# A change to a kernel

A Trainium2 kernel in Tile for eight cores. Each change is traced through the code before it is run; then its result is given, and at the end why.

## The inputs

From the reference program:

~~~python
kernel_name = 'mk_decoder_preln_d1_seqx_r4_385c3f'
~~~

The reference program's inputs, by name, type and shape, before any split over the cores:

~~~text
x: bfloat16 [8, 256, 512]
ctx_2048: bfloat16 [8, 256, 512]
L0_attn_Wq: bfloat16 [512, 512]
L0_attn_bq: bfloat16 [512]
L0_attn_Wk: bfloat16 [512, 512]
L0_attn_bk: bfloat16 [512]
L0_attn_Wv: bfloat16 [512, 512]
L0_attn_bv: bfloat16 [512]
L0_attn_Wo: bfloat16 [512, 512]
L0_attn_bo: bfloat16 [512]
L0_xattn_ssm_kernel: bfloat16 [32, 512]
L0_xattn_D: bfloat16 [32]
L0_ffn_w_router: bfloat16 [8, 512]
L0_ffn_w1: bfloat16 [8, 352, 512]
L0_ffn_w2: bfloat16 [8, 512, 352]
L0_ffn_w3: bfloat16 [8, 352, 512]
~~~

## The kernel

This version passes the check below.

~~~python
import math
import ml_dtypes
import numpy as np
import concourse.bass as bass
from concourse import mybir
from concourse.kernels.custom_comms.mesh import tile_mesh_allgather_device
from concourse.libnrt import ArmIdentity, PhysicalAddress, get_dma_mask_from_physical
BF = mybir.dt.bfloat16
F32 = mybir.dt.float32
ALU = mybir.AluOpType
ACT = mybir.ActivationFunctionType
AX = mybir.AxisListType
H, D, E = 16, 32, 512
NX, FE = 8, 352
CAP = 64
OFF = [0, 8, 15, 21, 26, 30, 33, 35, 36]
def input_shard_spec():
    batch = (("core_a", "core_b", "hbm"), None, None)
    return {"x": batch, "ctx_2048": batch}
def _slopes():
    start = 2 ** (-(2 ** -(math.log2(H) - 3)))
    return [start * start**i for i in range(H)]
def _aug_rows():
    bf = ml_dtypes.bfloat16
    a = np.zeros((128, 4, 2, 128), np.float32)
    sl = np.asarray(_slopes(), np.float32)
    for g in range(4):
        for c in range(4):
            a[32 * g + c, c] = 1.0
            a[32 * g + 4 + c, c] = 1.0
            rest = (sl[4 * c + g] * np.arange(256, dtype=np.float32)).reshape(2, 128)
            for r in range(3):
                term = rest.astype(bf).astype(np.float32)
                a[32 * g + 8 + r, c] = term
                rest = rest - term
    return a.astype(bf)
def kernel(tc, ins, outs):
    nc = tc.nc
    out = outs[0]
    slopes = _slopes()
    from contextlib import ExitStack
    with ExitStack() as es:
        cst = es.enter_context(tc.tile_pool(name="cst", bufs=1))
        wts = es.enter_context(tc.tile_pool(name="wts", bufs=1))
        big = es.enter_context(tc.tile_pool(name="big", bufs=1))
        wk = es.enter_context(tc.tile_pool(name="wk", bufs=2))
        sm = es.enter_context(tc.tile_pool(name="sm", bufs=4))
        dr = es.enter_context(tc.tile_pool(name="dr", bufs=1, space=bass.MemoryType.DRAM))
        pp = es.enter_context(tc.tile_pool(name="pp", bufs=7, space=bass.MemoryType.PSUM))
        es.enter_context(tc.manual_schedule())
        def ps(shape=(128, 512), dt=F32, tag="ps"):
            return pp.tile(list(shape), dt, tag=tag, name=tag, bufs={"ps": 6, "acc": 2}[tag])
        xin = big.tile([128, 2, E], BF, name="xin", tag="xin")
        nc.sync.dma_start(out=xin[:, 0, :], in_=ins["x"][0, 0:128, :])
        nc.scalar.dma_start(out=xin[:, 1, :], in_=ins["x"][0, 128:256, :])
        wqkvo = {}
        def load_w(n):
            w = wts.tile([128, 4, E], BF, name=n, tag=n)
            nc.sync.dma_start_transpose(out=w[:], in_=ins["L0_attn_" + n][:, :])
            wqkvo[n] = w
        kern = big.tile([32, 640], BF, name="kern")
        dcol = big.tile([32, 1], BF, name="dcol")
        brow = cst.tile([1, 2, E], BF, name="brow")
        bqk8 = cst.tile([8, 128], BF, name="bqk8")
        wrow = cst.tile([8, E], BF, name="wrow")
        aug_d = nc.inline_tensor(_aug_rows(), name="aug_rows")
        aug = cst.tile([128, 4, 2, 128], BF, name="aug")
        load_w("Wq")
        for i, n in enumerate(("bq", "bk")):
            nc.scalar.dma_start(out=bqk8[4 * i : 4 * i + 4, :], in_=ins["L0_attn_" + n][:].rearrange("(c p) -> c p", p=128))
        nc.scalar.dma_start(out=kern[:, 128:640], in_=ins["L0_xattn_ssm_kernel"][:, :])
        nc.scalar.dma_start(out=dcol[:], in_=ins["L0_xattn_D"][:].rearrange("(h o) -> h o", o=1))
        load_w("Wk")
        ctxT = big.tile([128, 4, 256], BF, name="ctxT")
        nc.sync.dma_start_transpose(out=ctxT[:], in_=ins["ctx_2048"][0])
        load_w("Wv")
        for i, n in enumerate(("bv", "bo")):
            nc.sync.dma_start(out=brow[0:1, i, :], in_=ins["L0_attn_" + n][:].rearrange("(o e) -> o e", o=1))
        nc.sync.dma_start(out=aug[:], in_=aug_d[:, :, :, :])
        nc.sync.dma_start(out=wrow[:], in_=ins["L0_ffn_w_router"][:, :])
        dist = cst.tile([128, 384], F32, name="dist")
        nc.gpsimd.iota(dist[:, 0:128], pattern=[[1, 128]], base=0, channel_multiplier=0,
                       allow_small_or_imprecise_dtypes=True)
        nc.gpsimd.iota(dist[:, 128:384], pattern=[[1, 256]], base=0, channel_multiplier=0,
                       allow_small_or_imprecise_dtypes=True)
        nc.gpsimd.affine_select(out=dist[:, 0:128], in_=dist[:, 0:128], pattern=[[-1, 128]], compare_op=ALU.is_ge,
                                fill=-1e30, base=0, channel_multiplier=1)
        nc.gpsimd.affine_select(out=dist[:, 128:384], in_=dist[:, 128:384], pattern=[[-1, 256]], compare_op=ALU.is_ge,
                                fill=-1e30, base=128, channel_multiplier=1)
        ident = cst.tile([128, 128], BF, name="ident")
        nc.gpsimd.memset(ident[:], 1.0)
        nc.gpsimd.affine_select(out=ident[:], in_=ident[:], pattern=[[-1, 128]], compare_op=ALU.is_equal,
                                fill=0.0, base=0, channel_multiplier=1)
        flip = cst.tile([128, 128], BF, name="flip")
        nc.gpsimd.memset(flip[:], 1.0)
        nc.gpsimd.affine_select(out=flip[:], in_=flip[:], pattern=[[1, 128]], compare_op=ALU.is_equal,
                                fill=0.0, base=-127, channel_multiplier=1)
        cmask = cst.tile([128, 1, 128], BF, name="cmask")
        nc.gpsimd.memset(cmask[:], 0.0)
        before = cst.tile([128, 128], BF, name="before")
        slots = cst.tile([128, NX, CAP], BF, name="slots")
        onec = cst.tile([128, 128], BF, name="onec")
        zeros = cst.tile([128, 512], BF, name="zeros")
        nc.vector.memset(zeros[:], 0.0)
        mhalf = cst.tile([128, 1], F32, name="mhalf")
        nc.vector.memset(mhalf[:], -0.5)
        ones = cst.tile([1, 128], BF, name="ones")
        nc.vector.memset(ones[:], 1.0)
        mm = big.tile([128, 2, 4, 32], BF, name="mm")
        nc.vector.memset(mm[:], 0.0)
        nc.vector.memset(mm[:, :, :, 8:11], 1.0)
        nc.vector.memset(kern[:, 0:128], 0.0)
        bias = big.tile([128, H, 384], F32, name="bias", tag="bias")
        def bias_rows(h0, h1):
            for h in range(h0, h1):
                nc.vector.tensor_scalar(bias[:, h, :], dist[:], float(slopes[h]), None, ALU.mult)
        junk_bank = ps(tag="acc")
        def fill(n):
            p = junk_bank
            for _ in range(n):
                nc.tensor.matmul(p[:], lhsT=zeros[:, 0:128], rhs=zeros[:], start=True, stop=True)
        class LN:
            def __init__(self, src, name, dst=None):
                self.src = src
                self.st = sm.tile([128, 6], F32, name="st", tag="st")
                self.mv = sm.tile([128, 2], F32, name="mv", tag="mv")
                self.ve = sm.tile([128, 1], F32, name="ve", tag="ve")
                self.rs = sm.tile([128, 1], F32, name="rs", tag="rs")
                self.y = wk.tile([128, E], BF, name=name, tag="lnout", bufs=2)[:] if dst is None else dst
            def stats(self):
                nc.vector.bn_stats(self.st[:], self.src)
                nc.vector.bn_aggr(self.mv[:], self.st[:])
                nc.vector.tensor_scalar(self.ve[:], self.mv[:, 1:2], 1e-5, None, ALU.add)
                nc.gpsimd.tensor_tensor(self.rs[:], self.ve[:], mhalf[:], ALU.pow)
                return self
            def apply(self):
                nc.vector.tensor_scalar(self.y, self.src, self.mv[:, 0:1], self.rs[:], ALU.subtract, ALU.mult)
                return self
            def transposed(self, dst):
                p = ps((128, 4, 128), BF)
                for c in range(4):
                    nc.tensor.transpose(p[:, c, :], self.y[:, c * 128 : (c + 1) * 128], ident[:])
                nc.scalar.copy(dst, p[:])
        xnT = big.tile([128, 4, 256], BF, name="xnT", tag="xnT")
        bias_rows(0, 2)
        fill(9)
        l0 = LN(xin[:, 0, :], "xn")
        l1 = LN(xin[:, 1, :], "xn")
        l0.stats()
        l1.stats()
        l0.apply()
        l1.apply()
        nc.gpsimd.affine_select(out=cmask[:, 0, :], in_=cmask[:, 0, :], pattern=[[1, 128]], compare_op=ALU.is_ge,
                                fill=-1e30, base=0, channel_multiplier=-1)
        va = big.tile([128, 2, H, 33], BF, name="va")
        nc.gpsimd.memset(va[:, :, :, 32:33], 1.0)
        nc.gpsimd.memset(before[:], 1.0)
        nc.gpsimd.affine_select(out=before[:], in_=before[:], pattern=[[1, 128]], compare_op=ALU.is_gt,
                                fill=0.0, base=0, channel_multiplier=-1)
        nc.gpsimd.iota(slots[:], pattern=[[0, NX], [1, CAP]], base=-128, channel_multiplier=0,
                       allow_small_or_imprecise_dtypes=True)
        nc.gpsimd.memset(onec[:], 1.0)
        permute = cst.tile([128, 128], BF, name="permute")
        nc.gpsimd.tensor_copy(permute[:].rearrange("p (j h) -> p j h", j=8), ident[:].rearrange("p (h j) -> p j h", j=8))
        l0.transposed(xnT[:, :, 0:128])
        l1.transposed(xnT[:, :, 128:256])
        scale = 1.0 / math.sqrt(D)
        bqkT = cst.tile([128, 8], F32, name="bqkT")
        p = ps((128, 8), BF)
        nc.tensor.transpose(p[:], bqk8[:], ident[0:8, 0:8])
        nc.vector.tensor_scalar(bqkT[:, 0:4], p[:, 0:4], scale, None, ALU.mult)
        nc.vector.tensor_copy(bqkT[:, 4:8], p[:, 4:8])
        nc.vector.tensor_add(kern[:, 128:129], kern[:, 128:129], dcol[:])
        kscr = dr.tile([32, 640], BF, name="kscr")
        nc.sync.dma_start(out=kscr[:, :], in_=kern[:])
        load_w("Wo")
        toep = big.tile([128, 16, 576], BF, name="toep", tag="toep")
        for p0 in (0, 8):
            for a in range(2):
                src = kscr[2 * p0 + a : 2 * p0 + a + 1, 1:513]
                src = bass.AP(tensor=src.tensor, offset=src.offset, ap=[[1, 64], [1280, 8], [1, 576]])
                nc.sync.dma_start(out=toep[64 * a : 64 * a + 64, p0 : p0 + 8, :], in_=src)
        wq, wkk, wv, wo = (wqkvo[n] for n in ("Wq", "Wk", "Wv", "Wo"))
        w13, w2c, w2pad = {}, {}, []
        def load_w13(e0):
            if e0 == 6:
                v = big.tile([128, 2, 4, 2 * FE], BF, name="w13_6")[:]
            else:
                v = wts.tile([128, 2, 4, 2 * FE], BF, name=f"w13_{e0}")[:]
            for a, n in enumerate(("L0_ffn_w1", "L0_ffn_w3")):
                nc.sync.dma_start_transpose(out=v[:, a], in_=ins[n][e0 : e0 + 2].rearrange("e f h -> (e f) h"))
            for e in (e0, e0 + 1):
                w13[e] = [v[:, a, :, (e - e0) * FE : (e - e0 + 1) * FE] for a in range(2)]
        def load_w2(e0, n):
            v = wts.tile([128, 3, n, E], BF, name=f"w2_{e0}")[:]
            rows = ins["L0_ffn_w2"][e0 : e0 + n].rearrange("e h f -> (e h) f")
            flat = v.rearrange("p a e f -> p a (e f)")
            nc.sync.dma_start_transpose(out=flat[:, 0:2], in_=rows[:, 0:256])
            nc.sync.dma_start_transpose(out=flat[:, 2:3], in_=rows[:, 224:352])
            for e in range(e0, e0 + n):
                w2c[e] = v[:, :, e - e0, :]
        def zero_pad(e0, n):
            for e in range(e0, e0 + n):
                nc.gpsimd.memset(w2c[e][0:32, 2, :], 0.0)
        load_w13(0)
        load_w2(0, 4)
        load_w13(2)
        load_w13(4)
        load_w2(4, 2)
        bias_rows(2, 12)
        for h in range(12, 16):
            nc.gpsimd.tensor_scalar(bias[:, h, :], dist[:], float(slopes[h]), None, ALU.mult)
        qT = big.tile([128, 4, 256], BF, name="qT")
        kT = big.tile([128, 4, 256], BF, name="kT")
        def project(w, c, p):
            for k in range(4):
                nc.tensor.matmul(p[:, c % 2, :], lhsT=w[:, k, c * 128 : (c + 1) * 128], rhs=xnT[:, k, :],
                                 start=(k == 0), stop=(k == 3), skip_group_check=True)
        kT2 = big.tile([128, 8, 8, 16], BF, name="kT2", tag="kT2")
        kv = big.tile([128, 8, 36, 16], BF, name="kv")
        y = big.tile([128, 4, 36, 32], BF, name="y")
        def flips():
            src = ctxT[:].rearrange("p l (h a i) -> p l h a i", a=2, i=8)
            for half in range(2):
                p = ps((128, 4, 16, 8))
                for a in range(2):
                    nc.tensor.matmul(p[64 * a : 64 * a + 64], lhsT=flip[:, 64 - 64 * half : 128 - 64 * half],
                                     rhs=src[:, :, :, a, :], start=True, stop=True, skip_group_check=True)
                for l in range(4):
                    nc.scalar.copy(kT2[:, 2 * l + half].rearrange("p i h -> p h i"), p[:, l])
        for c2 in range(2):
            p = ps((128, 2, 256))
            for c in (2 * c2, 2 * c2 + 1):
                project(wq, c, p)
            for c in (2 * c2, 2 * c2 + 1):
                nc.scalar.activation(qT[:, c, :], p[:, c % 2, :], ACT.Identity, bias=bqkT[:, c : c + 1], scale=scale)
        p = ps((128, 2, 256))
        project(wkk, 0, p)
        project(wkk, 1, p)
        nc.vector.tensor_tensor(kT[:, 0:2, :], p[:], bqkT[:, 4:6].rearrange("p (c o) -> p c o", o=1)
                                .to_broadcast([128, 2, 256]), ALU.add)
        flips()
        p = ps((128, 2, 256))
        project(wkk, 2, p)
        mneg = big.tile([128, 2, 4, 4], F32, name="mneg")
        mT = big.tile([128, 256], BF, name="mT")
        PT = big.tile([128, 3, 4, 4, 128], BF, name="PT", tag="PT")
        rm = {}
        def rm_mm0(c0, g0):
            if c0 == 0:
                rm[0, g0] = [ps((128, 4, 128)) for _ in range(2)]
            for c in (c0, c0 + 1):
                for g in (g0, g0 + 1):
                    r = slice(32 * g, 32 * g + 32)
                    nc.tensor.matmul(rm[0, g0][g - g0][:, c, :], lhsT=qT[r, c, 0:128], rhs=kT[r, c, 0:128],
                                     start=True, stop=True, skip_group_check=True)
        def rm_mm1(c0, g0):
            tiles = rm[1, c0, g0] = [ps((128, 2, 256)) for _ in range(2)]
            for cc in range(2):
                for g in (g0, g0 + 1):
                    r = slice(32 * g, 32 * g + 32)
                    nc.tensor.matmul(tiles[g - g0][:, cc, :], lhsT=qT[r, c0 + cc, 128:256], rhs=kT[r, c0 + cc, :],
                                     start=True, stop=True, skip_group_check=True)
        def rm_dve(t, c0, g0):
            nk = 128 * (t + 1)
            tiles = rm.pop((1, c0, g0)) if t else rm[0, g0]
            for g in (g0, g0 + 1):
                for cc in range(2):
                    h = 4 * (c0 + cc) + g
                    junk = wk.tile([128, 256], BF, name="junk")
                    nc.vector.tensor_tensor_reduce(
                        out=junk[:, 0:nk], in0=tiles[g - g0][:, c0 + cc if t == 0 else cc, :],
                        in1=bias[:, h, 0:128] if t == 0 else bias[:, h, 128:384],
                        scale=-1.0, scalar=3.0e38, op0=ALU.add, op1=ALU.min,
                        accum_out=mneg[:, t, g, c0 + cc : c0 + cc + 1])
        def max_split(t):
            nc.vector.tensor_copy(mm[:, t, :, 0:4], mneg[:, t])
            nc.vector.tensor_tensor(mm[:, t, :, 4:8], mneg[:, t], mm[:, t, :, 0:4], ALU.subtract)
        def max_rows(t):
            p = ps((128, 128), BF)
            nc.tensor.transpose(p[:], mm[:, t].rearrange("p g r -> p (g r)"), ident[:])
            nc.scalar.copy(mT[:, t * 128 : t * 128 + 128], p[:])
        sc = {}
        def scores(t, kt, g0):
            qs = slice(t * 128, t * 128 + 128)
            tiles = {g: ps((128, 4, 128)) for g in (g0, g0 + 1)}
            if kt == t:
                for g in tiles:
                    nc.tensor.matmul(tiles[g][:], lhsT=ident[:], rhs=cmask[:].to_broadcast([128, 4, 128]),
                                     start=True, stop=False, skip_group_check=True)
            for c in range(4):
                for g in tiles:
                    r = slice(32 * g, 32 * g + 32)
                    nc.tensor.matmul(tiles[g][:, c, :], lhsT=kT[r, c, kt * 128 : kt * 128 + 128],
                                     rhs=qT[r, c, qs], start=(kt != t and c == 0), stop=False, skip_group_check=True)
            sc[t, kt, g0] = tiles
        def expo_mm(t, kt, g0):
            qs = slice(t * 128, t * 128 + 128)
            tiles = sc[t, kt, g0]
            for c in range(4):
                for g in tiles:
                    r = slice(32 * g, 32 * g + 32)
                    nc.tensor.matmul(tiles[g][:, c, :], lhsT=aug[r, c, kt, :],
                                     rhs=mT[r, qs], start=False, stop=True, skip_group_check=True)
        def expo_act(t, kt, g):
            nc.scalar.activation(PT[:, t + kt, g], sc[t, kt, g & 2][g][:], ACT.Exp)
        def expo(t, kt, g0):
            expo_mm(t, kt, g0)
            expo_act(t, kt, g0)
            expo_act(t, kt, g0 + 1)
            sc.pop((t, kt, g0))
        def v_begin(t):
            p = ps(tag="acc" if t == 0 else "ps")
            nc.tensor.matmul(p[:], lhsT=ones[:], rhs=brow[0:1, 0, :], start=True, stop=False, skip_group_check=True)
            v_some(p, t, 0, 2)
            return p
        def v_some(p, t, k0, k1):
            for k in range(k0, k1):
                nc.tensor.matmul(p[:], lhsT=xnT[:, k, t * 128 : (t + 1) * 128], rhs=wv[:, k, :],
                                 start=False, stop=(k == 3), skip_group_check=True)
        def v_end(p, t):
            v_some(p, t, 2, 4)
            nc.scalar.copy(va[:, t, :, 0:32], p[:].rearrange("p (h d) -> p h d", d=32))
        pv, oo = {}, {}
        def pv_mm(t):
            for hb in range(2):
                p = pv[t, hb] = ps((128, 8, 33))
                for hh in range(8):
                    h = 8 * hb + hh
                    c, g = h // 4, h % 4
                    for kt in range(t + 1):
                        nc.tensor.matmul(p[:, hh, :], lhsT=PT[:, t + kt, g, c, :], rhs=va[:, kt, h, :],
                                         start=(kt == 0), stop=(kt == t), skip_group_check=True)
        def pv_norm(t):
            o = oo[t] = wk.tile([128, E], BF, name="o")
            for hb in range(2):
                p = pv.pop((t, hb))
                rc = sm.tile([128, 8, 1], F32, name="rc", tag="rc")
                nc.vector.reciprocal(rc[:], p[:, :, 32:33])
                nc.vector.tensor_tensor(o[:, hb * 256 : (hb + 1) * 256].rearrange("p (h d) -> p h d", d=32),
                                        p[:, :, 0:32], rc[:].to_broadcast([128, 8, 32]), ALU.mult)
        def attn_tr(t):
            o = oo.pop(t)
            pT = ps((128, 4, 128), BF)
            for c in range(4):
                nc.tensor.transpose(pT[:, c, :], o[:, c * 128 : (c + 1) * 128], ident[:])
            oT = oo[t] = wk.tile([128, 4, 128], BF, name="oT")
            nc.scalar.copy(oT[:].rearrange("p c (j h) -> p c h j", j=8), pT[:].rearrange("p c (h j) -> p c h j", j=8))
        acc = {}
        def attn_pre(t):
            acc[t] = ps(tag="acc")
            nc.tensor.matmul(acc[t][:], lhsT=permute[:], rhs=xin[:, t, :], start=True, stop=False, skip_group_check=True)
            nc.tensor.matmul(acc[t][:], lhsT=ones[:], rhs=brow[0:1, 1, :], start=False, stop=False,
                             skip_group_check=True)
        def attn_wo(t):
            oT = oo.pop(t)
            for c in range(4):
                nc.tensor.matmul(acc[t][:], lhsT=oT[:, c, :], rhs=wo[:, c, :], start=False, stop=(c == 3),
                                 skip_group_check=True)
        def pairs(engine, i):
            n = 8 - i
            engine.tensor_tensor(kv[:, :, OFF[i] : OFF[i + 1], :], kT2[:, :, i:8, :],
                                 kT2[:, :, i : i + 1, :].to_broadcast([128, 8, n, 16]), ALU.mult)
        def conv(p0, n, defer=False):
            tiles = [ps((128, 3, 4, 36)) for _ in range(2)]
            for hh in range(n):
                for d in range(-1, 7):
                    ob0 = (d + 1) // 2
                    for a in range(2):
                        r = slice(64 * a, 64 * a + 64)
                        nc.tensor.matmul(
                            tiles[a][:, hh, ob0:4, :],
                            lhsT=toep[r, p0 + hh, (d + 1) * 64 : (d + 1) * 64 + 128],
                            rhs=kv[r, 2 * ob0 - d : 7 - d : 2, :, p0 + hh],
                            start=(d == -1),
                            stop=(d == 6),
                            skip_group_check=True,
                        )
            def evac():
                for a in range(2):
                    dst = y[:].rearrange("p l r (h a) -> p a h l r", a=2)[:, a, p0 : p0 + n]
                    nc.scalar.copy(dst, tiles[a][:, 0:n])
            return evac if defer else evac()
        xn3T = big.tile([128, 4, 256], BF, name="xn3T", tag="xnT")
        wrt = cst.tile([128, 4, NX], BF, name="wrt")
        q2s = {}
        def router_weights():
            p = ps((128, 4, NX), BF)
            for c in range(4):
                nc.tensor.transpose(p[:, c, :], wrow[:, c * 128 : (c + 1) * 128], ident[0:8, 0:8])
            nc.scalar.copy(wrt[:], p[:])
        def q_t(ln, t):
            q2 = q2s[t] = wk.tile([128, 4, 8, 16], BF, name="q2")
            ln.transposed(q2[:].rearrange("p l i h -> p l (i h)"))
        def gate(t, i):
            P, q2 = Pb[:, t], q2s[t]
            hs = slice(16 * t, 16 * t + 16)
            n = 8 - i
            nc.vector.tensor_tensor(P[:, :, i, i:8, :], y[:, :, OFF[i] : OFF[i + 1], hs],
                                    q2[:, :, i : i + 1, :].to_broadcast([128, 4, n, 16]), ALU.mult)
            if i < 7:
                nc.vector.tensor_tensor(P[:, :, i + 1 : 8, i, :], y[:, :, OFF[i] + 1 : OFF[i + 1], hs],
                                        q2[:, :, i + 1 : 8, :], ALU.mult)
        def gate_sum(t, r):
            for l in range(4):
                nc.tensor.matmul(acc[t][:, l * 128 : (l + 1) * 128], lhsT=Pb[:, t, l, r].rearrange("p j h -> p (j h)"),
                                 rhs=ident[:], start=False, stop=(r == 7), skip_group_check=True)
        xn3 = big.tile([128, 2, E], BF, name="xn3")
        posm = big.tile([128, 2, NX, 1], BF, name="posm")
        cw = big.tile([128, 2, NX, 1], BF, name="cw")
        sel = big.tile([128, 2, NX], BF, name="sel")
        lg = big.tile([128, 2, NX], F32, name="lg")
        m8 = big.tile([128, 2, 8], F32, name="m8")
        count = big.tile([128, 1], F32, name="count")
        counts8 = big.tile([128, 8, 1], F32, name="counts8")
        counti = big.tile([128, 1], mybir.dt.int32, name="counti")
        def choose(t):
            pl = ps((128, NX))
            for c in range(4):
                nc.tensor.matmul(pl[:], lhsT=xn3T[:, c, t * 128 : t * 128 + 128], rhs=wrt[:, c, :],
                                 start=(c == 0), stop=(c == 3))
            nc.vector.max(m8[:, t], pl[:])
            nc.vector.tensor_scalar(sel[:, t], pl[:], m8[:, t, 1:2], None, ALU.is_ge)
            nc.vector.tensor_copy(lg[:, t], pl[:])
        def rank(t):
            p = ps((128, NX))
            nc.tensor.matmul(p[:], lhsT=before[:], rhs=sel[:, t], start=True, stop=True)
            nc.vector.scalar_tensor_tensor(posm[:, t, :, 0], sel[:, t], -128.0, p[:], ALU.mult, ALU.add)
        def one_hot(t, base):
            d = wk.tile([128, NX, CAP], BF, name="d")
            key = posm[:, t]
            if base:
                key = sm.tile([128, NX, 1], BF, name="key", tag="key")
                nc.vector.tensor_scalar(key[:], posm[:, t], float(-base), None, ALU.add)
                key = key[:]
            nc.vector.tensor_tensor(d[:], slots[:], key.to_broadcast([128, NX, CAP]), ALU.is_equal)
            return d
        def mix(t):
            df = sm.tile([128, 1], F32, name="df", tag="df")
            nc.vector.tensor_tensor(df[:], m8[:, t, 0:1], m8[:, t, 1:2], ALU.subtract)
            th = sm.tile([128, 1], F32, name="th", tag="th")
            nc.scalar.activation(th[:], df[:], ACT.Tanh, scale=0.5)
            return th
        def mix_rows(t, th):
            eq = sm.tile([128, NX], F32, name="eq", tag="eq")
            nc.vector.tensor_scalar(eq[:], lg[:, t], m8[:, t, 0:1], None, ALU.is_ge)
            wlo = sm.tile([128, 1], F32, name="wlo", tag="wlo")
            nc.vector.tensor_scalar(wlo[:], th[:], -0.5, 0.5, ALU.mult, ALU.add)
            mk = sm.tile([128, NX], F32, name="mk", tag="mk")
            nc.vector.tensor_scalar(mk[:], sel[:, t], wlo[:], None, ALU.mult)
            nc.vector.scalar_tensor_tensor(cw[:, t, :, 0], eq[:], th[:], mk[:], ALU.mult, ALU.add)
        def gather(t, d, tag, between=None):
            xg = wts.tile([128, 4, NX, CAP], BF, name="xg", tag=tag)
            for c in range(4):
                p = ps((128, NX, CAP))
                nc.tensor.matmul(p[:], lhsT=xn3[:, t, c * 128 : (c + 1) * 128], rhs=d[:], start=True, stop=True)
                (nc.vector.tensor_copy if c % 2 else nc.scalar.copy)(xg[:, c], p[:])
                if c == 1 and between is not None:
                    between()
            return xg
        def back_dve(t, d):
            dw = wk.tile([128, NX, CAP], BF, name="dw")
            nc.vector.tensor_tensor(dw[:], d[:], cw[:, t].to_broadcast([128, NX, CAP]), ALU.mult)
            return dw
        def back_pe(dw):
            p = ps((128, 4, 128), BF)
            for q in range(4):
                nc.tensor.transpose(p[:, q, :], dw[:, 2 * q : 2 * q + 2, :].rearrange("p e s -> p (e s)"), ident[:])
            wt = wk.tile([128, 4, 128], BF, name="wt")
            nc.scalar.copy(wt[:], p[:])
            return wt
        fin = big.tile([128, 2, E], BF, name="fin", tag="xin")
        def gates_mm(xg, q):
            hh = []
            for a in range(2):
                p = ps((128, FE))
                for k in range(4):
                    for e in range(2):
                        nc.tensor.matmul(p[CAP * e : CAP * e + CAP], lhsT=xg[:, k, 2 * q + e, :],
                                         rhs=w13[2 * q + e][a][:, k, :],
                                         start=(k == 0), stop=(k == 3), skip_group_check=True)
                hh.append(p)
            s = wk.tile([128, FE], BF, name="s")
            nc.scalar.activation(s[:], hh[0][:], ACT.Silu)
            return s, hh[1]
        def gates_dve(sh):
            gw = wk.tile([128, FE], BF, name="gw")
            nc.vector.tensor_tensor(gw[:], sh[0][:], sh[1][:], ALU.mult)
            return gw
        def hidden_t(gw):
            p = ps((128, 3, 128), BF)
            for j, f0 in enumerate((0, 128, 224)):
                nc.tensor.transpose(p[:, j, :], gw[:, f0 : f0 + 128], ident[:])
            gT = wk.tile([128, 3, 128], BF, name="gT", bufs=3)
            nc.scalar.copy(gT[:], p[:])
            return gT
        yb_of = []
        def down(t, q, gw):
            p = ps()
            for j in range(3):
                for e in range(2):
                    nc.tensor.matmul(p[CAP * e : CAP * e + CAP], lhsT=gw[:, j, CAP * e : CAP * e + CAP], rhs=w2c[2 * q + e][:, j, :],
                                     start=(j == 0), stop=(j == 2), skip_group_check=True)
            nc.scalar.copy(yb_of[0][:, t, q, :], p[:])
        def down_half(t, q, gw, c):
            p = ps((128, 256))
            for j in range(3):
                for e in range(2):
                    nc.tensor.matmul(p[CAP * e : CAP * e + CAP], lhsT=gw[:, j, CAP * e : CAP * e + CAP],
                                     rhs=w2c[2 * q + e][:, j, c : c + 256],
                                     start=(j == 0), stop=(j == 2), skip_group_check=True)
            (nc.vector.tensor_copy if c else nc.scalar.copy)(yb_of[0][:, t, q, c : c + 256], p[:])
        def combine_half(t, wt, c):
            for q in range(4):
                nc.tensor.matmul(acc[t][:, c : c + 256], lhsT=wt[:, q, :], rhs=yb_of[0][:, t, q, c : c + 256],
                                 start=False, stop=(q == 3), skip_group_check=True)
            (nc.vector.tensor_copy if c else nc.scalar.copy)(fin[:, t, c : c + 256], acc[t][:, c : c + 256])
        def combine(t, wt):
            for q in range(4):
                nc.tensor.matmul(acc[t][:], lhsT=wt[:, q, :], rhs=yb_of[0][:, t, q, :],
                                 start=False, stop=(q == 3), skip_group_check=True)
        def finish(t):
            nc.scalar.copy(fin[:, t, :], acc[t][:])
        def max_count():
            p = ps((128, 2, NX))
            for t in range(2):
                nc.tensor.matmul(p[:, t, :], lhsT=onec[:], rhs=sel[:, t], start=True, stop=True, skip_group_check=True)
            nc.vector.reduce_max(count[:], p[:].rearrange("p t e -> p (t e)"), axis=AX.X)
            with tc.collective(replica_groups=[list(range(8))], shared_outs=[counts8[:]], sems=1) as cc:
                cc.remote_dma_broadcast_einops(counts8[:], count[:], remote_sem=cc.sems[0],
                                               repeat="R p f -> S p R f")
                cc.wait_inc(cc.sems[0], 16, acquire=[counts8[:]])
        def chip_count():
            nc.vector.reduce_max(counti[:], counts8[:].rearrange("p r o -> p (r o)"), axis=AX.X)
        load_w13(6)
        load_w2(6, 2)
        rm_mm0(0, 0)
        rm_mm0(0, 2)
        project(wkk, 3, p)
        for c in (2, 3):
            nc.scalar.activation(kT[:, c, :], p[:, c % 2, :], ACT.Identity, bias=bqkT[:, 4 + c : 5 + c])
        rm_dve(0, 0, 0)
        rm_dve(0, 0, 2)
        v0 = v_begin(0)
        rm_mm0(2, 0)
        rm_mm0(2, 2)
        rm_dve(0, 2, 0)
        rm_dve(0, 2, 2)
        rm.pop((0, 0)), rm.pop((0, 2))
        max_split(0)
        for i in range(1, 8):
            pairs(nc.gpsimd, i)
        rm_mm1(0, 0)
        rm_dve(1, 0, 0)
        v_end(v0, 0)
        scores(0, 0, 0)
        rm_mm1(0, 2)
        max_rows(0)
        rm_dve(1, 0, 2)
        fill(1)
        expo(0, 0, 0)
        scores(0, 0, 2)
        expo(0, 0, 2)
        rm_mm1(2, 0)
        rm_dve(1, 2, 0)
        pairs(nc.vector, 0)
        attn_pre(0)
        attn_pre(1)
        pv_mm(0)
        pv_norm(0)
        rm_mm1(2, 2)
        rm_dve(1, 2, 2)
        max_split(1)
        v_end(v_begin(1), 1)
        Pb = big.tile([128, 2, 4, 8, 8, 16], BF, name="P", tag="bias")
        attn_tr(0)
        conv(0, 2)
        attn_wo(0)
        max_rows(1)
        a0 = LN(acc[0][:], "qn").stats()
        scores(1, 1, 0)
        expo(1, 1, 0)
        conv(2, 3)
        a0.apply()
        conv(5, 3)
        q_t(a0, 0)
        scores(1, 1, 2)
        expo(1, 1, 2)
        for i in range(8):
            gate(0, i)
        scores(1, 0, 0)
        expo(1, 0, 0)
        conv(8, 1)
        for r in range(3):
            gate_sum(0, r)
        scores(1, 0, 2)
        expo(1, 0, 2)
        pre = cst.tile([1, 1], BF, name="pre")
        nc.scalar.activation(pre[:], PT[0:1, 1, 3, 3, 127:128], ACT.Silu)
        for r in range(3, 8):
            gate_sum(0, r)
        b0 = LN(acc[0][:], "xn3", xn3[:, 0, :]).stats()
        pv_mm(1)
        yb_of.append(big.tile([128, 2, 4, E], BF, name="yb", tag="PT"))
        evac9 = conv(9, 2, defer=True)
        pv_norm(1)
        b0.apply()
        attn_tr(1)
        evac9()
        router_weights()
        evac11 = conv(11, 1, defer=True)
        b0.transposed(xn3T[:, :, 0:128])
        zero_pad(0, 4)
        evac11()
        attn_wo(1)
        choose(0)
        a1 = LN(acc[1][:], "qn").stats()
        conv(12, 1)
        rank(0)
        th0 = mix(0)
        conv(13, 3)
        d0 = one_hot(0, 0)
        a1.apply()
        xg0 = gather(0, d0, "Wq")
        q_t(a1, 1)
        h00 = gates_mm(xg0, 0)
        for i in range(4):
            gate(1, i)
        h01 = gates_mm(xg0, 1)
        g00 = gates_dve(h00)
        for r in range(4):
            gate_sum(1, r)
        for i in range(4, 8):
            gate(1, i)
        t00 = hidden_t(g00)
        for r in range(4, 8):
            gate_sum(1, r)
        g01 = gates_dve(h01)
        b1 = LN(acc[1][:], "xn3", xn3[:, 1, :]).stats()
        down(0, 0, t00)
        h02 = gates_mm(xg0, 2)
        b1.apply()
        t01 = hidden_t(g01)
        g02 = gates_dve(h02)
        b1.transposed(xn3T[:, :, 128:256])
        down(0, 1, t01)
        t02 = hidden_t(g02)
        choose(1)
        h03 = gates_mm(xg0, 3)
        rank(1)
        zero_pad(4, 2)
        d1 = one_hot(1, 0)
        g03 = gates_dve(h03)
        down(0, 2, t02)
        t03s = []
        xg1 = gather(1, d1, "Wk", lambda: t03s.append(hidden_t(g03)))
        t03 = t03s[0]
        th1 = mix(1)
        mix_rows(0, th0)
        dw0 = back_dve(0, d0)
        zero_pad(6, 2)
        max_count()
        down(0, 3, t03)
        h10 = gates_mm(xg1, 0)
        wt0 = back_pe(dw0)
        g10 = gates_dve(h10)
        mix_rows(1, th1)
        dw1 = back_dve(1, d1)
        h11 = gates_mm(xg1, 1)
        t10 = hidden_t(g10)
        combine(0, wt0)
        finish(0)
        g11 = gates_dve(h11)
        h12 = gates_mm(xg1, 2)
        wt1 = back_pe(dw1)
        down(1, 0, t10)
        t11 = hidden_t(g11)
        g12 = gates_dve(h12)
        h13 = gates_mm(xg1, 3)
        t12 = hidden_t(g12)
        down(1, 1, t11)
        g13 = gates_dve(h13)
        t13 = hidden_t(g13)
        down(1, 2, t12)
        down_half(1, 3, t13, 0)
        down_half(1, 3, t13, 256)
        combine_half(1, wt1, 0)
        combine_half(1, wt1, 256)
        pieces = [(0, 0, E), (1, 0, 256), (1, 256, 256)]
        land = [dr.tile([8, 128, n], BF, name=f"land{t}{c}") for t, c, n in pieces]
        for t, c, n in pieces:
            (nc.scalar if t else nc.sync).dma_start(
                out=out[0, t * 128 : (t + 1) * 128, c : c + n].rearrange("(h j) e -> j h e", j=8),
                in_=fin[:, t, c : c + n])
        phys = {ArmIdentity(k, n=128).logical: k for k in range(128)}
        with tc.collective(replica_groups=[list(range(8))], shared_outs=[l[:] for l in land], sems=3) as cc:
            for arm in tc.SwitchCoreId([mybir.EngineType.Pool, mybir.EngineType.SP], n=128):
                me = arm.logical % 8
                root = phys[arm.logical - me]
                if me == 0:
                    cc.wait_entry_barrier(synchronizes=[l[:] for l in land])
                    counts = [bin(get_dma_mask_from_physical(phys[arm.logical + r], root)).count("1")
                              for r in range(1, 8)]
                    for i, (t, c, n) in enumerate(pieces):
                        cc.wait_inc(cc.sems[i], sum(counts), acquire=[land[i][:]])
                        nc.sync.dma_start(out=out[1:8, t * 128 : (t + 1) * 128, c : c + n], in_=land[i][1:8])
                else:
                    pa = PhysicalAddress.from_phys(root, node_id=arm.node_id_4)
                    for i, (t, c, n) in enumerate(pieces):
                        cc.remote_dma(land[i].rearrange("b (h j) e -> b j h e", j=8)[me], fin[:, t, c : c + n],
                                      remote_sem=cc.sems[i], pid=pa.pnc, routing_id=pa.rid,
                                      dma_engine_mask=get_dma_mask_from_physical(int(arm), root))
        chip_count()
        most = nc.values_load(counti[0:1, 0:1], engines=(mybir.EngineType.PE, mybir.EngineType.DVE,
                                                         mybir.EngineType.Activation, mybir.EngineType.Pool),
                              min_val=0, max_val=128)
        with tc.If(most > CAP):
            for t in range(2):
                d = one_hot(t, CAP)
                xg = gather(t, d, "Wv")
                wt = back_pe(back_dve(t, d))
                for q in range(4):
                    down(t, q, hidden_t(gates_dve(gates_mm(xg, q))))
                combine(t, wt)
                finish(t)
            mine = dr.tile([256, E], BF, name="mine")
            every = dr.tile([8, 256, E], BF, name="every")
            for t in range(2):
                nc.gpsimd.dma_start(out=mine[t * 128 : (t + 1) * 128].rearrange("(h j) e -> j h e", j=8),
                                    in_=fin[:, t, :])
            tile_mesh_allgather_device(tc, every[:].rearrange("r t e -> (r t e)"), mine[:].rearrange("t e -> (t e)"),
                                       replica_groups=[list(range(8))], stream="rest")
            nc.gpsimd.dma_start(out=out[:, :, :].rearrange("b t e -> b (t e)"),
                                in_=every[:].rearrange("b t e -> b (t e)"))
~~~

## The check

Each version is built for the chip and then run in the instruction-level simulator with its race detector on. The run must end, and the outputs must be finite and agree with the reference within bounds. A version can fail by a data race, a semaphore race, a deadlock, NaN or inf, wrong values, a read of memory that it has not written, or a refusal by the build. The simulator fills memory that was never written with NaN and refuses most reads of bytes that still belong to an earlier tile. Tile gives a tile its slot at its first write; tiles of one tag take their slots in the order in which the code first writes them, while other ready work may be reordered; a deadlock over slots is found when the kernel is built.

## Change 1, to the kernel above

~~~diff
--- before.py
+++ after.py
@@ -284,7 +284,7 @@
         def scores(t, kt, g0):
             qs = slice(t * 128, t * 128 + 128)
             tiles = {g: ps((128, 4, 128)) for g in (g0, g0 + 1)}
-            if kt == t:
+            if t == 0:
                 for g in tiles:
                     nc.tensor.matmul(tiles[g][:], lhsT=ident[:], rhs=cmask[:].to_broadcast([128, 4, 128]),
                                      start=True, stop=False, skip_group_check=True)
@@ -292,7 +292,7 @@
                 for g in tiles:
                     r = slice(32 * g, 32 * g + 32)
                     nc.tensor.matmul(tiles[g][:, c, :], lhsT=kT[r, c, kt * 128 : kt * 128 + 128],
-                                     rhs=qT[r, c, qs], start=(kt != t and c == 0), stop=False, skip_group_check=True)
+                                     rhs=qT[r, c, qs], start=(t == 1 and c == 0), stop=False, skip_group_check=True)
             sc[t, kt, g0] = tiles
         def expo_mm(t, kt, g0):
             qs = slice(t * 128, t * 128 + 128)
@@ -304,6 +304,9 @@
                                      rhs=mT[r, qs], start=False, stop=True, skip_group_check=True)
         def expo_act(t, kt, g):
             nc.scalar.activation(PT[:, t + kt, g], sc[t, kt, g & 2][g][:], ACT.Exp)
+            if t == 1 and kt == 1:
+                nc.gpsimd.affine_select(out=PT[:, 2, g], in_=PT[:, 2, g], pattern=[[0, 4], [1, 128]],
+                                        compare_op=ALU.is_ge, fill=0.0, base=0, channel_multiplier=-1)
         def expo(t, kt, g0):
             expo_mm(t, kt, g0)
             expo_act(t, kt, g0)
~~~

### Trace

1. The diff, hunk by hunk.
 - `scores`, first hunk: the `ident` × `cmask` matmuls run only for `t == 0`, so `scores(1, 1, g0)` loses them; this touches `ps` banks (tag "ps").
 - `scores`, second hunk: `start` becomes `t == 1 and c == 0`.
 - `expo_act`: for t=1, kt=1 a GpSimd `affine_select` works in place on `PT[:, 2, g]`, shape [128, 4, 128] bf16 in SBUF.

2. Do the bits of each bank still start correctly? For (0,0) the mask matmul has `start=True` over all 512 columns and every score has `start=False`, as before. For (1,0), start is true at c=0 only, as before. For (1,1), c=0 now writes columns 0..127 of `tiles[g]` with start, which clears the bits of the whole bank over the four quadrants. The c=1, 2, 3 scores then find clear bits and overwrite their own 128 columns. `expo_mm` adds on set bits. The Trainium skill, page "PSUM — Partial Sum Buffer", states that clearing rule. Each g has its own bank, so one row group does not clear another's bits. The groups are sound.

3. Does the select keep the right triangle? PT has keys on partitions and (c, query) on the free dims. The pattern `[[0, 4], [1, 128]]` with `channel_multiplier=-1` gives q − p. At p=0 all 128 queries stay; at p=64 queries 64..127 stay; at p=127 only query 127 stays. `cmask` used the same expression with fill −1e30. Operand shapes agree, and both operands are SBUF, which GpSimd can reach.

4. Is the select ordered between its neighbours? ACT writes `PT[:, 2, g]`, Pool rewrites it, and `pv_mm(1)` reads `lhsT=PT[:, t + kt, g, c, :]` much later. All three name the same tile, so Tile makes the waits. On Pool the four selects follow `pairs(nc.gpsimd, 1..7)` and the `pow` of `a0.stats()`. The selects for g=0,1 need `expo(1, 1, 0)`, which depends on `max_rows(1)`, not on later Pool work. The next `pow`, from `b0`, comes later in the code. No cycle appears. `pre` reads slot 1, which the select does not touch. The later tile `yb` with tag "PT" is written after `pv_mm(1)` has read.

5. What does `Exp` see before the select? The row maximum in `mT` comes from `bias[:, h, 128:384]`, built from `dist`, whose future keys hold −1e30. It is therefore the maximum over allowed keys only. `aug` adds slope × key position for every key: `rest = sl * arange(256)`. A future key thus gets slope × (k − q) plus a difference of two score terms, and nothing now subtracts 1e30.

6. How large is that? `start = 2 ** (-(2 ** -(4 - 3)))` = 0.7071, the slope of head 0, which is g=0, c=0. In tile 1, query 128 with key 255 is 127 ahead: 0.7071 × 127 = 89.80. At distance 126, two pairs give 89.10. The fp32 limit of exp is ln(3.4e38) = 88.72. A middle case, distance 64, gives 45.3, finite. Head 1 with slope 0.5 reaches 63.5, finite. So only three pairs of head 0 per core can overflow.

7. Can the score difference keep those three below 88.72? It would need about −1.08 for the farthest pair and −0.38 for the other two. The row maximum may exceed the own-key score, which lowers the exponent somewhat, but eight cores with different batches give 24 such pairs. With layer-normed inputs and scores of order one or smaller, some pair on some core exceeds the limit. `Exp` then writes inf to `PT[:, 2, 0]`.

8. Does the select remove the inf? It chooses fill 0.0 at those positions, so `pv_mm(1)` reads zero and the sums would be right if an intermediate inf is tolerated. Whether the simulator rejects an infinite instruction result is not printed; the kernel's own masks use finite −1e30 throughout. The Trainium skill does not say how an inf passing through a select is treated.

9. Weighing: the PSUM groups, triangle and ordering hold. The exposed place is `nc.scalar.activation(PT[:, t + kt, g], ...)` with an exponent near 89.8 in the discarded triangle. An inf on the way is very likely, and the later select comes after the write. The forecast is a failure through inf, with a pass possible if only the final outputs are inspected.

Verdict before the run: it produces NaN or inf (chance of passing: 37 in 100).

### Result

The version produced NaN or inf.

~~~text
concourse.bass_interp.WorkerFailure: Worker process crashed during simulation: 1 (exit code 1), 2 (exit code 1), 3 (exit code 1), 4 (exit code 1), 5 (exit code 1), 6 (exit code 1), 7 (exit code 1), 8 (exit code 1)
Worker 1 raised bass_rust.NonfiniteError: dt.float32@ps_628_set:[[512, 128], [1, 512]]_acted has 3 nonfinite elements, 0.00457763671875%
(The other workers' errors are in this exception's `raised`, and on stderr.)
~~~

## Trying a fix

Steps 6 and 7 found it. The failing value is the `Exp` result of worker 1 on a 512 × 128 `ps` tile; 3 of 65536 elements is the printed 0.00457763671875%, matching the three head 0 pairs. A repair must keep discarded exponents below 88.72 before `affine_select`.

~~~diff
--- before.py
+++ after.py
@@ -29,5 +29,5 @@
             a[32 * g + c, c] = 1.0
             a[32 * g + 4 + c, c] = 1.0
-            rest = (sl[4 * c + g] * np.arange(256, dtype=np.float32)).reshape(2, 128)
+            rest = (sl[4 * c + g] * np.arange(256, dtype=np.float32) - 16.0).reshape(2, 128)
             for r in range(3):
                 term = rest.astype(bf).astype(np.float32)
~~~

Every exponent drops by 16, so the farthest future pair falls from about 89.8 to 73.8 plus a small score difference, and the select then zeroes it. Numerators and the ones column of `va` shrink by the same factor, which `reciprocal` cancels. The largest allowed term is still about e^-16, well inside fp32 and bf16. Three bf16 terms hold the shifted values accurately. The remaining risk is a hidden fault in the Pool select's pattern or ordering. Chance of passing: 87 in 100.

The patched version passed the check.

The run confirms that the shifted exponents stay finite and that the select's pattern and its order on Pool pass the check; the patched version was not run on a chip. The patch cures the fault, since every exponent reaches `Exp` lower by 16 and none overflows on these inputs. It keeps the whole change and adds no order. It gives up only exponent range at the low end. The margin rests on score differences staying below about 15.

## Why change 1 failed

The simulator checks the activated value itself, the fp32 result of `Exp`, before any later instruction, so a select that follows comes too late for it. Before change 1, the `cmask` matmul put the exponent near −1e30 for future keys. The objection is the simulator's check; whether the select on a chip would turn those three positions into 0.0 before `pv_mm(1)` reads them was not run.

The trace in hindsight. The forecast was right. Steps 5 and 6 decided it. Step 6, "only three pairs of head 0 per core can overflow", is too strong: distance 125 gives 88.39, 0.33 short of 88.72, so a score difference above 0.33 would add pairs. The result settles the doubts in steps 7 and 8: the score differences did not keep all three pairs below the limit, and the checker rejects the activation's own result. The message prints a count of 3 and no positions, so that they are the pairs at distances 127 and 126 is inferred from the arithmetic. The margins recount as 1.08 and, from unrounded figures, 0.37; the 24 pairs recount correctly. Step 8 left the treatment of an intermediate inf open, and the verdict leaned on a guess there. The patched version bears out steps 2 to 4: without the mask matmul, the PSUM groups, the triangle and the ordering passed.

To carry over. When a mask moves from before an `Exp` to after it, compute the largest unmasked exponent, here slope × distance plus the score difference, against 88.72 in fp32, because the simulator rejects a nonfinite activation result even if a later select would discard it.
